# A change to a kernel

A Trainium2 kernel in Tile. Each change is traced through the code before it is run; then its result is given, and at the end why.

## The inputs

From the reference program:

~~~python
kernel_name = 'mk_sandwich_d2_jaxref_r8_67a172'
~~~

The reference program's inputs, by name, type and shape:

~~~text
L0_attn_x: float32 [16, 256, 128]
L0_attn_wq: float32 [128, 128]
L0_attn_wkv: float32 [256, 128]
L0_attn_wo: float32 [128, 128]
L0_attn_gamma: float32 [128]
L0_attn_beta: float32 [128]
L0_ffn_in_proj_w: float32 [384, 128]
L0_ffn_in_proj_b: float32 [384]
L0_ffn_out_w: float32 [128, 128]
L0_ffn_out_b: float32 [128]
L0_ffn_ln1_g: float32 [128]
L0_ffn_ln1_b: float32 [128]
L0_ffn_router_w: float32 [8, 128]
L0_ffn_router_b: float32 [8]
L0_ffn_w1: float32 [8, 128, 128]
L0_ffn_b1: float32 [8, 128]
L0_ffn_w2: float32 [8, 128, 128]
L0_ffn_b2: float32 [8, 128]
L0_ffn_ln2_g: float32 [128]
L0_ffn_ln2_b: float32 [128]
L1_attn_ln_g: float32 [128]
L1_attn_ln_b: float32 [128]
L1_attn_W_in: float32 [128, 256]
L1_attn_conv_w: float32 [128, 1, 4]
L1_attn_conv_b: float32 [128]
L1_attn_dt_w: float32 [128, 128]
L1_attn_dt_b: float32 [128]
L1_attn_B_w: float32 [128, 16]
L1_attn_C_w: float32 [128, 16]
L1_attn_log_A: float32 [128]
L1_attn_D_param: float32 [128]
L1_attn_W_out: float32 [128, 128]
L1_ffn_w1_w: float32 [512, 128]
L1_ffn_w1_s: float32 [512]
L1_ffn_w2_w: float32 [512, 128]
L1_ffn_w2_s: float32 [512]
L1_ffn_h1_w: float32 [512, 512]
L1_ffn_h1_s: float32 [512]
L1_ffn_h2_w: float32 [512, 512]
L1_ffn_h2_s: float32 [512]
L1_ffn_w3_w: float32 [128, 512]
L1_ffn_w3_s: float32 [128]
~~~

## The kernel

This version passes the check below. Parts that the changes do not touch are left out, as marked.

~~~python
import math
from contextlib import ExitStack, contextmanager
import concourse.bass as bass
import concourse.tile as tile
from concourse import mybir
from concourse.masks import make_identity
from concourse._compat import with_exitstack
F32 = mybir.dt.float32
F32R = mybir.dt.float32r
I32 = mybir.dt.int32
BF16 = mybir.dt.bfloat16
AF = mybir.ActivationFunctionType
ALU = mybir.AluOpType
AX = mybir.AxisListType
PSUM = bass.MemoryType.PSUM
P = 128
NS = 16
# ... lines 18 to 20 left out
NE = 8
DS = 16
KC = 4
G = 4
NG = NS // G
GN = G * P
EPS = 1e-5
BIG = 1e30
BK = 32
def bc(ap, dims):
    return bass.AP(ap.tensor, ap.offset, [list(ap.ap[0])] + [list(d) for d in dims])
@with_exitstack
def sandwich_kernel(ctx: ExitStack, tc: tile.TileContext, I: dict, out: bass.AP):
    nc = tc.nc
    V, S, PL, PE = nc.vector, nc.scalar, nc.gpsimd, nc.tensor
    x = I["x"]
    const = ctx.enter_context(tc.tile_pool(name="const", bufs=1))
    w_pool = [None]
    small = ctx.enter_context(tc.tile_pool(name="small", bufs=4))
    ps_mm = ctx.enter_context(tc.tile_pool(name="ps_mm", bufs=5, space=PSUM))
    ps_sc = ctx.enter_context(tc.tile_pool(name="ps_sc", bufs=2, space=PSUM))
    ps_x = ctx.enter_context(tc.tile_pool(name="ps_x", bufs=1, space=PSUM))
    def mm_tile():
        return ps_mm.tile([P, GN], F32, tag="mm", name="mm")
# ... lines 45 to 51 left out
    X = const.tile([P, 2, NS, P], F32, name="X")
# ... lines 53 to 57 left out
    ident = const.tile([P, P], F32, name="ident")
# ... lines 59 to 61 left out
    def load(name, shape=None, src=None, q=None, pool=None):
        pool = pool or w_pool[0]
        src = I[name] if src is None else src
        t = pool.tile(list(shape or src.shape), F32, name="c_" + name)
        (q or nc.sync).dma_start(out=t, in_=src)
        return t
    def load_row(name):
        n = I[name].shape[0]
        return load(name, [P, n], I[name].partition_broadcast(P))
    def load_col(name):
        return load(name, [P, 1], I[name].rearrange("(p o) -> p o", o=1))
    def pool(name, bufs=1, side="left", space=None):
        kw = {} if space is None else {"space": space}
        return tc.tile_pool(name=name, bufs=bufs, side=side, reuse_waits="tile", **kw)
    def weave(jobs, every=1, newest_first=False):
        jobs, active, t = list(jobs), [], 0
        while jobs or active:
            if jobs and t % every == 0:
                active.append(jobs.pop(0))
            for g in active[::-1] if newest_first else list(active):
                try:
                    next(g)
                except StopIteration:
                    active.remove(g)
            t += 1
            yield
    def run(jobs, done):
        jobs = list(jobs)
        while jobs:
            for job in list(jobs):
                name, before, g = job
                if done.issuperset(before):
                    mark = next(g, 0)
                    done.add(name if mark == 0 else mark)
                    if mark == 0:
                        jobs.remove(job)
    def keep(v, base, ch, pattern):
        PL.affine_select(
            out=v, in_=v, compare_op=ALU.is_ge, fill=0.0, base=base, pattern=pattern, channel_multiplier=ch
        )
    def row(t, n=G):
        return bc(t, [[0, n], [1, P]])
    def moments(st, n, rs=None):
        m, var, t, r = (small.tile([P, n], F32, tag=f"{x}{n}", name=f"{x}{n}") for x in ("mom", "var", "tmp", "rs"))
        rs = r if rs is None else rs
        V.tensor_tensor(t, st[:, :, 1], st[:, :, 4], ALU.subtract)
# ... lines 108 to 112 left out
        PL.tensor_scalar(rs, var, 1.0, EPS, ALU.mult, ALU.add)
        PL.tensor_tensor(rs, rs, mhalf[:, :n], ALU.pow)
        return m, var, rs
    def stats(src):
        n = len(src)
        st = small.tile([P, n, 6], F32, tag=f"st{n}", name="st")
        for i in range(n):
            V.bn_stats(st[:, i, :], src[i])
        if n > 4:
            return moments(st, n)
        mv = small.tile([P, n, 2], F32, tag=f"mv{n}", name="mv")
        for i in range(n):
            V.bn_aggr(mv[:, i, :], st[:, i, :])
        rs = small.tile([P, n], F32, tag=f"rs{n}", name="rs")
        PL.tensor_scalar(rs, mv[:, :, 1], 1.0, EPS, ALU.mult, ALU.add)
        PL.tensor_tensor(rs, rs, mhalf[:, :n], ALU.pow)
        return mv[:, :, 0], mv[:, :, 1], rs
    def apply_norm(dst, src, m, k, on_act=False):
        n = len(src)
        if on_act:
            nm = small.tile([P, n], F32, tag=f"nm{n}", name="nm")
            V.scalar_tensor_tensor(nm, m, -1.0, k, ALU.mult, ALU.mult)
        for i in range(n):
            if on_act:
                S.activation(dst[:, i, :], src[i], AF.Identity, bias=nm[:, i : i + 1], scale=k[:, i : i + 1])
            else:
                V.tensor_scalar(dst[:, i, :], src[i], m[:, i : i + 1], k[:, i : i + 1], ALU.subtract, ALU.mult)
    def blocks(t):
        return [t[:, i, :] for i in range(t.shape[1])]
    def norm(dst, src, on_act=False):
        m, _, rs = stats(blocks(src))
        apply_norm(dst, blocks(src), m, rs, on_act)
    def affine(t, g_row, b_row):
        PL.tensor_tensor(t, t, row(g_row), ALU.mult)
        PL.tensor_tensor(t, t, row(b_row), ALU.add)
    def transposed(src):
        ps = mm_tile()
        for i in range(G):
            PE.transpose(ps[:, i * P : (i + 1) * P], src[:, i, :], ident)
# ... lines 152 to 154 left out
    def flat(t):
        return t.rearrange("p g d -> p (g d)")
    def residual(c, g, y, src=None):
        xs = X[:, c, g * G : (g + 1) * G, :]
        norm(y, y if src is None else src, on_act=True)
        PL.tensor_tensor(xs, xs, y, ALU.add)
    def block_mask(pool, size):
        t = pool.tile([P, P // size], F32, name="of_block")
        PL.memset(t, 1.0)
        keep(t, 0, 1, [[-size, P // size]])
        keep(t, size - 1, -1, [[size, P // size]])
        return t
    def head_mask(pool):
        heads = pool.tile([P, 2, 8], F32, name="heads")
        PL.memset(heads, 1.0)
        keep(heads, 0, 1, [[-64, 2], [-HD, 8]])
        keep(heads, HD - 1, -1, [[64, 2], [HD, 8]])
        t = pool.tile([P, 8], F32, name="of_head")
        V.tensor_reduce(t, heads.rearrange("p r h -> p h r"), AX.X, ALU.max)
        return t
    def block_ident(pool):
        one = pool.tile([P, BK], F32, name="id32")
        V.tensor_reduce(one, ident.rearrange("p (r i) -> p i r", i=BK), AX.X, ALU.max)
        four = pool.tile([P, 4, BK], BF16, name="id4")
        V.tensor_copy(four, bc(one, [[0, 4], [1, BK]]))
        return one, four
    qk_scale = 1.0 / math.sqrt(HD)
# ... lines 182 to 187 stand in the diff
    TW = {"tw1T": (1, 4 * P), "tw2T": (1, 4 * P), "th1T": (4, 4 * P), "th2T": (4, 4 * P), "tw3T": (4, P)}
    def tern_src(n):
        return I[n].rearrange("(k p) o -> p k o", p=P)
    tmp = ExitStack()
    tmp_pool = tmp.enter_context(pool("tmp"))
    raw = tmp_pool.tile([P, 3 * GN + 8 * GN], F32, name="raw")
    o = 0
    for n, (k, w) in TW.items():
        for i in range(0, k, max(1, GN // w)):
            nc.sync.dma_start(
                out=raw[:, o : o + GN].rearrange("p (k o) -> p k o", o=w), in_=tern_src(n)[:, i : i + GN // w, :]
            )
            o += GN
    of_block = block_mask(const, BK)
    of_head = head_mask(const)
    id32, id4 = block_ident(const)
    early = const.tile([P, 1], F32, name="early")
    V.tensor_reduce(early, id32[:, 0:WIN], AX.X, ALU.max)
    oow_f = tmp_pool.tile([P, 4, QW], F32, name="oow_f")
    PL.memset(oow_f, 1.0)
    keep(oow_f, 0, 1, [[-BK, 4], [0, QW]])
    keep(oow_f, BK - 1, -1, [[BK, 4], [0, QW]])
    keep(oow_f, -1, -1, [[BK, 4], [1, QW]])
    keep(oow_f, WIN, 1, [[-BK, 4], [-1, QW]])
    oow1 = tmp_pool.tile([P, QW], F32, name="oow1")
    V.tensor_reduce(oow1, oow_f.rearrange("p r q -> p q r"), AX.X, ALU.max)
    oow = const.tile([P, QW], BF16, name="oow")
    V.tensor_scalar(oow, oow1, 1.0, BIG, ALU.subtract, ALU.mult)
    ahead = [None] * NG
    def first_stats(g):
        tiles = [X[:, c, g * G + i, :] for c in range(2) for i in range(G)]
        m, _, rs = stats(tiles)
        ahead[g] = [(m[:, c * G : (c + 1) * G], rs[:, c * G : (c + 1) * G]) for c in range(2)]
    for g in range(NG):
        first_stats(g)
    bits = const.tile([P, 1], I32, name="bits")
    any_bit = raw[:, 0:GN].bitcast(I32)
    for i in range(1, 11):
        V.tensor_tensor(any_bit, any_bit, raw[:, i * GN : (i + 1) * GN].bitcast(I32), ALU.bitwise_or)
    V.tensor_scalar(any_bit, any_bit, 0xFFF, None, ALU.bitwise_and)
    V.tensor_reduce(bits[:, 0:1], any_bit, AX.X, ALU.max)
    rest = const.tile([P, 2], F32, name="rest")
    V.tensor_copy(rest[:, 0:1], bits[:, 0:1])
    ps = mm_tile()
    PE.transpose(ps[0:1, :P], rest[:, 0:1], ident)
    V.tensor_reduce(rest[0:1, 1:2], ps[0:1, :P], AX.X, ALU.max)
    V.tensor_copy(bits[0:1, 0:1], rest[0:1, 1:2])
    tmp.close()
    with_rest = nc.values_load(bits[0:1, 0:1], min_val=0, max_val=0xFFF)
    def layers(exact):
        done = set()
        stacks = {n: ExitStack() for n in ("w", "a", "b", "h0", "m", "c", "d")}
        B_w = C_w = C_rep = W_in = W_out = conv_b = D_col = conv_w = dtB_w = dt_b = elsewhere = gamma = beta = half_of = inT = outT = in_b = ln_g = ln_b = m_in = m_out = m_same = mg = negA = s1 = s2 = sh1 = sh2 = s3 = same = same_block = x_b = None
        wc = stacks["w"].enter_context(pool("wc"))
        ag, ad = (stacks["a"].enter_context(pool(n, b)) for n, b in (("ag", 2), ("ad", 3)))
        bh0 = stacks["h0"].enter_context(pool("bh0", 1, "right"))
        ba = stacks["h0"].enter_context(pool("ba", 2, "right"))
        carry = ag.tile([P, NS // 2, 4, 2, HD], F32, name="carry", bufs=1)
        def scores(qe, kT, tau, s, r):
            rows = slice(r * 64, (r + 1) * 64)
            ps = sc_tile()[:, : 8 * QW].rearrange("p (h q) -> p h q", q=QW)
            PE.matmul(
                ps,
                lhsT=id4.rearrange("p j i -> p (j i)"),
                rhs=bc(oow, [[0, 8], [1, QW]]),
# ... lines 253 to 267 left out
            S.activation(tau[:, o : o + 8 * QW], ps.rearrange("p h q -> p (h q)"), AF.Sigmoid, scale=qk_scale)
# ... lines 269 to 280 left out
        def gather(ps, msgT, c, pair):
            m1 = ad.tile([P, 2, 4, 8, HD], F32, tag="m1", name="m1", bufs=2)
# ... lines 283 to 285 left out
            else:
                first = m1[:, 0, :, 0::4, :]
# ... lines 288 to 292 left out
        def front(c, g, u):
            n0 = g * G
# ... lines 295 to 297 left out
            m, rs = ahead[g][c]
# ... lines 299 to 357 left out
        def tail(c, g, u):
# ... lines 359 to 363 left out
            m, _, rs = stats(blocks(y))
# ... lines 365 to 368 left out
            m, _, rs = stats(blocks(y))
            yield
            apply_norm(y, blocks(y), m, rs, on_act=True)
            xs = X[:, c, g * G : (g + 1) * G, :]
            PL.tensor_tensor(xs, xs, y, ALU.add)
            yield
        def window_attention():
            index = [(c, g) for c in range(2) for g in range(NG)]
# ... lines 377 to 386 left out
            before = None
            for n in range(2 * len(units) + 1):
# ... lines 389 to 411 left out
                before = now
# ... lines 413 to 420 left out
        xb_h, xT_h = [], []
        def cross_tiles(pool):
            xb_h.append(pool.tile([P, NS, P], F32, name="xb"))
            xT_h.append(pool.tile([P, P, NS], F32, name="xTh"))
        cross_tiles(bh0)
        def cross_front(c, g):
            n0 = g * G
            xin = [X[:, c, n0 + i, :] for i in range(G)]
            m, _, rs = stats(xin)
# ... lines 430 to 474 left out
        def cross_scores(u, r):
            if r == 0:
                u["at"] = ba.tile([P, 2, 2, 8, BK], F32, tag="at", name="at")
# ... lines 478 to 509 left out
        def cross_values(u):
            at, ve = u["at"], u["ve"]
# ... lines 512 to 548 left out
        def cross_attention():
# ... lines 550 to 552 left out
            for n in range(16 + 2):
# ... lines 554 to 556 left out
                if n + 1 < 16:
                    if n == 7:
                        while not done.issuperset([("K", 1, g) for g in range(NG)]):
# ... lines 560 to 565 left out
                yield ("X", 0) if n == 9 else None
# ... lines 567 to 574 left out
        def constants():
            nonlocal B_w, C_w, C_rep, W_in, W_out, conv_b, D_col, conv_w, dtB_w, dt_b, elsewhere, gamma, beta, half_of, inT, outT, in_b, ln_g, ln_b, m_in, m_out, m_same, mg, negA, s1, s2, sh1, sh2, s3, same, same_block, x_b
            w_pool[0] = wc
            gamma, beta = load_row("gamma"), load_row("beta")
            inT, outT = load("inT"), load("outT")
            in_b = load("in_b", [P, 3], I["in_b"].rearrange("(k p) -> p k", p=P))
            x_b = load_row("out_b")
            ln_g, ln_b = load_col("ln_g"), load_col("ln_b")
            W_in = load("W_in")
            conv_w = load("conv_w")
            conv_b, D_col = load_col("conv_b"), load_col("D")
            dt_b = load_row("dt_b")
            dtB_w = wc.tile([P, P + DS], F32, name="dtB_w")
            nc.sync.dma_start(out=dtB_w[:, 0:P], in_=I["dt_w"])
            nc.sync.dma_start(out=dtB_w[:, P:], in_=I["B_w"])
            B_w, C_w = load("B_w"), load("C_w")
            W_out = load("W_out")
            s1, s2, sh1, sh2 = (load(n) for n in ("s1", "s2", "sh1", "sh2"))
            s3 = load_col("s3")
            negA = load_row("log_A")
            for _ in range(6):
                yield
            bv = ag.tile([P, P], F32, name="bv", bufs=1)
            V.tensor_copy(bv, bc(in_b[:, 2:3], [[0, P]]))
            ps = mm_tile()
# ... lines 600 to 602 left out
            V.tensor_copy(same_block, bc(of_block, [[1, 4], [0, HD]]))
            half_of = wc.tile([P, 2], F32, name="half_of")
            V.tensor_reduce(half_of, id32.rearrange("p (a b) -> p a b", b=NS), AX.X, ALU.max)
            elsewhere = wc.tile([P, 2, NS], BF16, name="elsewhere")
            V.tensor_scalar(elsewhere, bc(half_of, [[1, 2], [0, NS]]), 1.0, BIG, ALU.subtract, ALU.mult)
# ... lines 608 to 610 left out
            S.activation(negA, negA, AF.Exp)
            V.tensor_scalar(negA, negA, -1.0, None, ALU.mult)
            min_f = ag.tile([P, 4, P], F32, name="min_f", bufs=1)
            mout_f = ag.tile([P, 4 * 64 + P], F32, name="mout_f", bufs=1)
# ... lines 615 to 618 left out
            for i, h in enumerate(HALF):
                nb, w = P // (2 * h), 2 * h
                if h > 1:
                    v = min_f[:, i, :].rearrange("p (b x) -> p b x", x=w)
                    keep(v, -1, 1, [[-w, nb], [-1, w]])
                    keep(v, h - 1, -1, [[w, nb], [0, w]])
                v = mout_f[:, 64 * i : 64 * i + 64].rearrange("p (b y) -> p b y", y=h)
                keep(v, -h, 1, [[-w, nb], [0, h]])
                keep(v, h, -1, [[w, nb], [1, h]])
                v = mg[:, i, :].rearrange("p (b y) -> p b y", y=h)
                keep(v, 0, 1, [[-w, nb], [0, h]])
                keep(v, h - 1, -1, [[w, nb], [0, h]])
            v = min_f[:, 3, :].rearrange("p (n x) -> p n x", x=TS)
            keep(v, -1, 1, [[-TS, 8], [-1, TS]])
            keep(v, TS - 1, -1, [[TS, 8], [0, TS]])
            v = mout_f[:, 256:].rearrange("p (n x) -> p n x", x=TS)
            keep(v, 0, 1, [[-TS, 8], [0, TS]])
            keep(v, 0, -1, [[TS, 8], [1, TS]])
            same = wc.tile([P, 8], F32, name="same")
            PL.memset(same, 1.0)
            keep(same, 0, 1, [[-TS, 8]])
            keep(same, TS - 1, -1, [[TS, 8]])
            m_in = wc.tile([P, 4, P], F32R, name="m_in")
            m_out = wc.tile([P, 4 * 64 + P], F32R, name="m_out")
            m_same = wc.tile([P, 8, TS], F32R, name="m_same")
            V.tensor_copy(flat(m_in), flat(min_f))
            V.tensor_copy(m_out, mout_f)
            V.tensor_copy(m_same, bc(same, [[1, 8], [0, TS]]))
            C_rep = wc.tile([P, 8, DS], F32, name="C_rep")
            V.tensor_copy(C_rep, bc(C_w, [[0, 8], [1, DS]]))
            C_rep = flat(C_rep)
# ... lines 650 to 672 stand in the diff
            V.tensor_scalar(is_hi[:, 1:2], is_hi[:, 0:1], -1.0, 1.0, ALU.mult, ALU.add)
            V.tensor_copy(b2p, b2)
# ... lines 675 to 692 stand in the diff
                    else:
# ... lines 694 to 725 stand in the diff
            of_e = [[1, NS], [0, NE]]
            V.tensor_tensor(
                pb, ps[:, : NS * NE].rearrange("p (i e) -> p i e", e=NE), bc(rout_b, [[0, NS], [1, NE]]), ALU.add
            )
            V.tensor_reduce(r1, pb, AX.X, ALU.max)
            V.tensor_tensor(pb, pb, bc(r1, of_e), ALU.subtract)
            S.activation(flat(pb), flat(pb), AF.Exp)
            yield
            V.tensor_reduce(r1, pb, AX.X, ALU.add)
            V.reciprocal(r1, r1)
            V.tensor_tensor(pb, pb, bc(r1, of_e), ALU.mult)
            for i in range(NS):
                V.max(v[:, i, :], pb[:, i, :])
            second = bc(v[:, 0, 1:2], [[8, NS], [0, NE]])
            V.tensor_tensor(gt, pb, second, ALU.is_gt)
            V.tensor_tensor(q, pb, second, ALU.is_equal)
            V.tensor_reduce(r1, gt, AX.X, ALU.add)
            V.tensor_tensor_scan(flat(cnt), flat(after_first), flat(q), 0.0, ALU.mult, ALU.add)
            V.tensor_tensor(cnt, cnt, bc(r1, of_e), ALU.add)
# ... lines 745 to 802 stand in the diff
        def third_part():
            nonlocal b2, bg, bd, x_tail, states, rs_h
            stacks["h0"].close()
            b2, bg, bd = (stacks["c"].enter_context(pool(n, b, "right")) for n, b in (("b2", 2), ("bg", 1), ("bd", 1)))
            x_tail = b2.tile([P, NS, KC - 1], F32, name="x_tail", bufs=1)
            states = b2.tile([P, 2, P], F32, name="states", bufs=1)
            rs_h = [b2.tile([P, NS], F32, name=f"rs_h{c}", bufs=1) for c in range(2)]
            PL.memset(x_tail, 0.0)
            yield
        def ssm_in(c, g):
            n0 = g * G
            if g % 2 == 0:
                for of, t in ((xs_q, "xs"), (sz_q, "sz")):
                    of[c, g // 2] = b2.tile([P, 8, P], F32, tag=t, name=t)
            xin = [X[:, c, n0 + i, :] for i in range(G)]
            m, var, rs = stats(xin)
            V.tensor_copy(rs_h[c][:, n0 : n0 + G], rs)
            k = small.tile([P, G], F32, tag="k4", name="k4")
            V.tensor_tensor(k, rs, rs, ALU.mult)
# ... lines 822 to 824 left out
            V.tensor_tensor(k, k, rs, ALU.mult)
            yield
            xl = bg.tile([P, G, P], F32, tag="xl", name="xl", bufs=1)
            apply_norm(xl, xin, m, k)
# ... lines 829 to 831 left out
            S.activation(flat(xT), ps, AF.Identity, bias=ln_b, scale=ln_g)
            yield
            xp = bg.tile([P, G, KC - 1 + P], F32, tag="xp", name="xp")
            ps = mm_tile()
            PE.matmul(ps, lhsT=W_in[:, 0:P], rhs=flat(xT), start=True, stop=True)
            PL.tensor_copy(xp[:, :, 0 : KC - 1], x_tail[:, n0 : n0 + G, :])
            S.copy(xp[:, :, KC - 1 :], ps.rearrange("p (g t) -> p g t", t=P))
            if c == 0:
                PL.tensor_copy(x_tail[:, n0 : n0 + G, :], xp[:, :, P : P + KC - 1])
            ps = mm_tile()
            PE.matmul(ps, lhsT=W_in[:, P : 2 * P], rhs=flat(xT), start=True, stop=True)
            th = bg.tile([P, GN], F32, tag="th", name="th")
            S.activation(th, ps, AF.Tanh)
            V.scalar_tensor_tensor(flat(sz_q[c, g // 2][:, n0 % 8 : n0 % 8 + G, :]), th, 1.0, ps, ALU.add, ALU.mult)
# ... lines 846 to 850 left out
            th = bg.tile([P, GN], F32, tag="th", name="th")
            S.activation(th, flat(cv), AF.Tanh)
# ... lines 853 to 863 left out
        def ssm_quad(c, quad, q):
            sz = sz_q[c, q][:, :, quad * 64 : quad * 64 + 64]
            xs = xs_q[c, q][:, quad * 4 : quad * 4 + 4, :]
            xs_k = flat(xs)
            pd = [sc_tile() for _ in range(2)]
            v = bd.tile([P, 2, 2, P], F32, tag="sp_v", name="sp_v")
            for i in range(4):
                o = pd[i // 2][:, (i % 2) * 144 : (i % 2) * 144 + 144]
                PE.matmul(o, lhsT=xs[:, i, :], rhs=dtB_w, start=True, stop=True)
                if i % 2:
                    V.tensor_tensor(
                        v[:, i // 2], bc(pd[i // 2], [[144, 2], [1, P]]), bc(dt_b, [[0, 2], [1, P]]), ALU.add
                    )
            v = v.rearrange("p a b d -> p (a b d)")
            Bm = bd.tile([P, 4, 8, DS], F32, tag="Bm", name="Bm", bufs=2)
            for i in range(2):
                V.tensor_tensor(
                    Bm[:, 2 * i : 2 * i + 2, :, :],
                    bc(pd[i][:, P:], [[144, 2], [0, 8], [1, DS]]),
                    bc(same, [[0, 2], [1, 8], [0, DS]]),
                    ALU.mult,
                )
            ps = mm_tile()
            PE.matmul(ps[0:DS, :], lhsT=B_w, rhs=xs_k, start=True, stop=True)
            BT = bd.tile([DS, 4, P], F32, tag="BT", name="BT")
            S.copy(flat(BT), ps[0:DS, :])
            ps = mm_tile()
            PE.matmul(ps, lhsT=C_rep, rhs=xs_k, start=True, stop=True)
            CT = bd.tile([DS, 4, P], F32, tag="CT", name="CT")
            S.copy(flat(CT), ps[0:DS, :])
            Cm = bd.tile([P, 4, P], F32, tag="Cm", name="Cm", bufs=2)
            V.tensor_tensor(
                Cm.rearrange("p k (n t) -> p k n t", t=TS),
                ps.rearrange("p (k n t) -> p k n t", n=8, t=TS),
                bc(same, [[0, 4], [1, 8], [0, TS]]),
# ... lines 899 to 901 left out
            e, w, ln = (bd.tile([P, GN], F32, tag=t, name=t) for t in ("sp_e", "sp_w", "sp_ln"))
# ... lines 903 to 951 left out
            E = bd.tile([P, 4, 384], F32, tag="E", name="E")
# ... lines 953 to 969 left out
            first = c == 0 and quad == 0
# ... lines 971 to 1009 left out
        def ssm_out(c, g):
            n0 = g * G
# ... lines 1012 to 1021 left out
            m, _, rs = stats(blocks(y))
            yield
            apply_norm(y, blocks(y), m, rs, on_act=True)
            xs = X[:, c, n0 : n0 + G, :]
            PL.tensor_tensor(xs, xs, y, ALU.add)
            yield
        d1 = None
        def fourth_part():
            nonlocal d1
            stacks["m"].close()
            d1 = stacks["d"].enter_context(pool("d1"))
            yield
        def ffn(c, g):
            n0 = g * G
            xin = [X[:, c, n0 + i, :] for i in range(G)]
            m, _, rs = stats(xin)
            yield
            xn = g_tile(d1, "xn")
            apply_norm(xn, xin, m, rs)
            yield
            ps = transposed(xn)
            if exact:
                xh, xl = (d1.tile([P, GN], F32R, tag=t, name=t) for t in ("xh", "xl"))
                S.copy(xh, ps)
                V.tensor_tensor(xl, ps, xh.bitcast(F32), ALU.subtract)
                parts = [[xh, xl]]
            else:
                xT = g_tile(d1, "xT")
                S.copy(flat(xT), ps)
                parts = [[flat(xT)]]
            yield
            def product(ps, w, o, parts):
                n = len(parts) * len(parts[0])
                i = 0
                for k, xs in enumerate(parts):
                    for xp in xs:
                        PE.matmul(ps, lhsT=w[:, k, o * P : (o + 1) * P], rhs=xp, start=(i == 0), stop=(i == n - 1))
                        i += 1
            def layer(tag, bufs, unit, parts):
                if exact:
                    hi, lo = (d1.tile([P, 4, GN], F32R, tag=tag + t, name=tag + t, bufs=bufs) for t in "hl")
                    for o in range(4):
                        f = d1.tile([P, GN], F32, tag="f", name="f", bufs=2)
                        unit(o, f, parts)
                        if o % 2:
                            V.tensor_copy(hi[:, o, :], f)
                            PL.tensor_tensor(lo[:, o, :], f, hi[:, o, :].bitcast(F32), ALU.subtract)
                        else:
                            S.copy(hi[:, o, :], f)
                            V.tensor_tensor(lo[:, o, :], f, hi[:, o, :].bitcast(F32), ALU.subtract)
                    return [[hi[:, k, :], lo[:, k, :]] for k in range(4)]
                f = d1.tile([P, 4, GN], F32, tag=tag + "h", name=tag, bufs=bufs)
# ... lines 1074 to 1076 left out
            def gate(o, f, parts):
                pa, pb = mm_tile(), mm_tile()
                product(pa, tw["tw1T"], o, parts)
                product(pb, tw["tw2T"], o, parts)
                a = d1.tile([P, GN], F32, tag="a", name="a")
                S.activation(a, pa, AF.Tanh, scale=s1[:, o : o + 1])
                V.scalar_tensor_tensor(a, a, 1.0, pa, ALU.add, ALU.mult)
                V.scalar_tensor_tensor(f, pb, s2[:, o : o + 1], a, ALU.mult, ALU.mult)
            def hidden(wn, sc):
                def unit(o, f, parts):
                    ps = mm_tile()
                    product(ps, tw[wn], o, parts)
                    S.activation(f, ps, AF.Gelu, scale=sc[:, o : o + 1])
# ... lines 1090 to 1092 left out
            yield ("F2", c, g)
# ... lines 1094 to 1100 left out
            ps = mm_tile()
            product(ps, tw["tw3T"], 0, parts)
            yT = g_tile(d1, "xT")
            S.activation(flat(yT), ps, AF.Identity, scale=s3)
            yield
            ps = transposed(yT)
            po = blocks(ps.rearrange("p (j c) -> p j c", c=P))
            m, _, rs = stats(po)
            yield
            y = g_tile(d1, "y")
            apply_norm(y, po, m, rs, on_act=True)
            xs = X[:, c, n0 : n0 + G, :]
            PL.tensor_tensor(xs, xs, y, ALU.add)
            nc.sync.dma_start(
                out=out[n0 : n0 + G, c * P : (c + 1) * P, :].rearrange("n t d -> t n d"),
                in_=X[:, c, n0 : n0 + G, :],
            )
            yield
        groups = [(c, g) for c in range(2) for g in range(NG)]
        quads = [("Q", c, q, i) for c in range(2) for q in range(2) for i in range(2)]
        jobs = [("W", (), window_attention()), ("C", (), constants())]
# ... lines 1122 to 1142 stand in the diff
    with tc.If(with_rest < 1) as is_exact:
        layers(True)
    with is_exact.Else():
        layers(False)
def _arrays(d):
    import numpy as np
    f = lambda name: np.asarray(d[name])
    wkv = f("L0_attn_wkv").reshape(NH, 2, HD, P)
    a, b, s, t = "L0_attn_", "L0_ffn_", "L1_attn_", "L1_ffn_"
    got = {
        "x": f(a + "x"),
        "wqT": f(a + "wq").T,
        "wkT": wkv[:, 0].reshape(P, P).T,
        "wvT": wkv[:, 1].reshape(P, P).T,
        "woT": f(a + "wo").T,
        "gamma": f(a + "gamma"),
        "beta": f(a + "beta"),
        "inT": f(b + "in_proj_w").T,
        "in_b": f(b + "in_proj_b"),
        "outT": f(b + "out_w").T,
        "out_b": f(b + "out_b"),
        "ln1_g": f(b + "ln1_g"),
        "ln1_b": f(b + "ln1_b"),
        "ln2_g": f(b + "ln2_g"),
# ... lines 1167 to 1175 stand in the diff
        "W_in": f(s + "W_in"),
        "conv_w": f(s + "conv_w").reshape(P, KC),
        "conv_b": f(s + "conv_b"),
        "dt_w": f(s + "dt_w"),
        "dt_b": f(s + "dt_b"),
        "B_w": f(s + "B_w"),
        "C_w": f(s + "C_w"),
        "log_A": f(s + "log_A"),
        "D": f(s + "D_param"),
        "W_out": f(s + "W_out"),
        "tw1T": f(t + "w1_w").T,
        "tw2T": f(t + "w2_w").T,
        "th1T": f(t + "h1_w").T,
        "th2T": f(t + "h2_w").T,
        "tw3T": f(t + "w3_w").T,
        "s1": f(t + "w1_s").reshape(4, P).T,
        "s2": f(t + "w2_s").reshape(4, P).T,
        "sh1": f(t + "h1_s").reshape(4, P).T,
        "sh2": f(t + "h2_s").reshape(4, P).T,
        "s3": f(t + "w3_s"),
    }
    return {k: np.ascontiguousarray(v) for k, v in got.items()}
def kernel(**inputs):
    import concourse.bacc as bacc
    from concourse.bass_utils import run_bass_kernel_spmd
# ... lines 1201 to 1205 left out
    out = nc.dram_tensor("out_0", (NS, 2 * P, P), F32, kind="ExternalOutput").ap()
# ... lines 1207 to 1210 left out
~~~

## The check

Each version is built for the chip and then run in the instruction-level simulator with its race detector on. The run must end, and the outputs must be finite and agree with the reference within bounds. A version can fail by a data race, a semaphore race, a deadlock, NaN or inf, wrong values, a read of memory that it has not written, or a refusal by the build. The simulator fills memory that was never written with NaN and refuses most reads of bytes that still belong to an earlier tile. Tile gives a tile its slot at its first write; tiles of one tag take their slots in the order in which the code first writes them, while other ready work may be reordered; a deadlock over slots is found when the kernel is built.

## Change 1, to the kernel above

~~~diff
--- before.py
+++ after.py
@@ -182,6 +182,7 @@
     QW = BK + WIN
     QS = P + WIN
     TS = 16
+    NT = NS + NE - 2
     HALF = (8, 4, 2, 1)
     w_pool[0] = const
     wqT, wkT, wvT, woT = (load(n, q=nc.scalar) for n in ("wqT", "wkT", "wvT", "woT"))
@@ -650,23 +651,21 @@
             yield
         def second_part():
             nonlocal tw_pool, wm, bh1, bm
-            nonlocal routT, rout_b, ln1_g, ln1_b, ln2_g, ln2_b, w1T, w2T, b1T, b2p, of_expert, after_first
+            nonlocal routT, rout_b, ln1_g, ln1_b, ln2_g, ln2_b, b1, b2p, after_first, after_first_n, earlier, ones, iota, row_f, h_dram, o_dram
             stacks["a"].close()
             tw_pool = stacks["b"].enter_context(pool("tw"))
             wm, bh1, bm = (stacks["m"].enter_context(pool(n, b)) for n, b in (("wm", 1), ("bh1", 1), ("bm", 2)))
             cross_tiles(bh1)
             w_pool[0] = wm
             routT, rout_b = load("routT"), load_row("rout_b")
-            ln1_g, ln1_b = load_col("ln1_g"), load_col("ln1_b")
+            ln1_g, ln1_b = load_row("ln1_g"), load_row("ln1_b")
             ln2_g, ln2_b = load_row("ln2_g"), load_row("ln2_b")
-            w1T = load("w1T", [P, NE, P], I["w1T"].rearrange("e i o -> i e o"), nc.gpsimd)
-            w2T = load("w2T", [P, NE, P], I["w2T"].rearrange("e i o -> i e o"), nc.gpsimd)
-            b1T = load("b1T")
+            b1 = load("b1")
             b2 = wm.tile([2 * NE, P], F32, name="b2")
             for i in range(2):
                 nc.gpsimd.dma_start(out=b2[i * NE : (i + 1) * NE, :], in_=I["b2"])
             b2p = wm.tile([2 * NE, P], F32R, name="b2p")
-            b2l = wm.tile([2 * NE, P], F32, name="b2l")
+            b2l = wm.tile([2 * NE, P], F32, tag="once", name="b2l")
             is_hi = wm.tile([2 * NE, 2], F32, name="is_hi")
             PL.memset(is_hi, 1.0)
             keep(is_hi[:, 0:1], NE - 1, -1, [[0, 1]])
@@ -675,18 +674,41 @@
             V.tensor_tensor(b2l, b2, b2p.bitcast(F32), ALU.subtract)
             V.tensor_scalar(b2l, b2l, is_hi[:, 1:2], None, ALU.mult)
             V.scalar_tensor_tensor(b2p, b2p.bitcast(F32), is_hi[:, 0:1], b2l, ALU.mult, ALU.add)
-            of_expert = wm.tile([NE, NE, P], BF16, name="of_expert")
-            V.tensor_copy(of_expert, bc(ident[0:NE, 0:NE], [[1, NE], [0, P]]))
             after_first = wm.tile([P, NS, NE], F32, name="after_first")
             PL.memset(after_first, 1.0)
             PL.memset(after_first[:, :, 0:1], 0.0)
+            after_first_n = wm.tile([P, NE, NS], F32, name="after_first_n")
+            PL.memset(after_first_n, 1.0)
+            PL.memset(after_first_n[:, :, 0:1], 0.0)
+            earlier_f = wm.tile([P, P], F32, tag="once", name="earlier_f")
+            PL.memset(earlier_f, 1.0)
+            keep(earlier_f, -1, -1, [[1, P]])
+            earlier = wm.tile([P, P], BF16, name="earlier")
+            V.tensor_copy(earlier, earlier_f)
+            ones = wm.tile([P, P], BF16, name="ones")
+            V.memset(ones, 1.0)
+            iota_i = wm.tile([P, P], I32, tag="once", name="iota_i")
+            PL.iota(iota_i, [[1, P]], base=0, channel_multiplier=0)
+            iota = wm.tile([P, P], BF16, name="iota")
+            V.tensor_copy(iota, iota_i)
+            of_row = wm.tile([P, 1], I32, name="of_row")
+            PL.iota(of_row, [[0, 1]], base=0, channel_multiplier=1)
+            row_f = wm.tile([P, 2], F32, name="row_f")
+            V.tensor_copy(row_f[:, 0:1], of_row)
+            V.tensor_scalar(of_row, of_row, NE - 1, None, ALU.bitwise_and)
+            V.tensor_copy(row_f[:, 1:2], of_row)
+            h_dram, o_dram = (
+                [stacks["m"].enter_context(tc.tile_pool(name=f"{n}{c}", bufs=1, space=bass.MemoryType.DRAM)).tile(
+                    [k * P, P], F32, name=f"{n}{c}") for c in range(2)]
+                for n, k in (("hd", NS), ("od", NT))
+            )
             yield
         def ternary():
             for n, (k, o) in TW.items():
                 w = tw[n] = tw_pool.tile([P, k, o], F32R if exact else F32, name="w_" + n)
                 for i in range(k):
                     if exact:
-                        t = bm.tile([P, 4 * P], F32, tag="raw", name="raw")[:, :o]
+                        t = bm.tile([P, 4 * P], F32, tag="raw", name="raw", bufs=1)[:, :o]
                         nc.sync.dma_start(out=t, in_=tern_src(n)[:, i, :])
                         yield
                         PL.tensor_copy(w[:, i, :], t)
@@ -694,32 +716,36 @@
                         nc.sync.dma_start(out=w[:, i, :], in_=tern_src(n)[:, i, :])
         tw_pool = wm = bh1 = bm = None
         tw = {}
-        routT = rout_b = ln1_g = ln1_b = ln2_g = ln2_b = w1T = w2T = b1T = b2p = of_expert = after_first = None
-        hT_h, mask_h = {}, {}
-        def before_experts(c, g):
+        routT = rout_b = ln1_g = ln1_b = ln2_g = ln2_b = b1 = b2p = after_first = after_first_n = None
+        earlier = ones = iota = row_f = h_dram = o_dram = None
+        slot_h, from_h, of_h, b1_h, hot_h = {}, {}, {}, {}, {}
+        def h_rows(c, g):
+            return h_dram[c][g * GN : (g + 1) * GN, :].rearrange("(n p) d -> p n d", p=P)
+        def before_experts(c, g, logits):
             n0 = g * G
             ps = mm_tile()
             for i in range(G):
                 PE.matmul(ps[:, i * P : (i + 1) * P], lhsT=xT_h[c][:, :, n0 + i], rhs=outT, start=True, stop=True)
-            h = bm.tile([P, G, P], F32, tag="h", name="h")
-            V.tensor_tensor(h, ps.rearrange("p (n d) -> p n d", d=P), xb_h[c][:, n0 : n0 + G, :], ALU.add)
+            h = xb_h[c][:, n0 : n0 + G, :]
+            V.tensor_tensor(h, ps.rearrange("p (n d) -> p n d", d=P), h, ALU.add)
             m, _, rs = stats(blocks(h))
             yield
-            apply_norm(h, blocks(h), m, rs)
+            for i in range(G):
+                V.scalar_tensor_tensor(h[:, i, :], h[:, i, :], m[:, i : i + 1], ln1_g, ALU.subtract, ALU.mult)
+                V.scalar_tensor_tensor(h[:, i, :], h[:, i, :], rs[:, i : i + 1], ln1_b, ALU.mult, ALU.add)
+            nc.sync.dma_start(out=h_rows(c, g), in_=h)
             yield
             ps = transposed(h)
-            hT = hT_h[c, g] = bm.tile([P, GN], F32, tag="hT", name="hT", bufs=NG + 1)
-            S.activation(hT, ps, AF.Identity, bias=ln1_b, scale=ln1_g)
+            hT = bm.tile([P, GN], F32, tag="hsT", name="hT", bufs=2)
+            S.copy(hT, ps)
+            for i in range(G):
+                o = (n0 + i) * NE
+                PE.matmul(logits[:, o : o + NE], lhsT=hT[:, i * P : (i + 1) * P], rhs=routT, start=True, stop=True)
         def route(c):
-            yield from weave([before_experts(c, g) for g in range(NG)])
-            ps = mm_tile()
-            for i in range(NS):
-                PE.matmul(
-                    ps[:, i * NE : (i + 1) * NE], lhsT=hT_h[c, i // G][:, i % G * P : (i % G + 1) * P], rhs=routT,
-                    start=True, stop=True,
-                )
+            ps = ps_x.tile([P, GN], F32, tag="acc", name="logits")
+            yield from weave([before_experts(c, g, ps) for g in range(NG)])
             pb, q, gt, sel, cnt, v = (
-                small.tile([P, NS, NE], F32, tag="r_" + n, name="r_" + n, bufs=1)
+                bm.tile([P, NS, NE], F32, tag="r_" + n, name="r_" + n, bufs=1)
                 for n in ("pb", "q", "gt", "sel", "cnt", "v")
             )
             r1 = small.tile([P, NS], F32, tag="r1", name="r1")
@@ -745,58 +771,157 @@
             V.scalar_tensor_tensor(sel, cnt, 2.0, q, ALU.is_le, ALU.mult)
             V.tensor_tensor(sel, sel, gt, ALU.add)
             V.tensor_tensor_scan(flat(cnt), flat(after_first), flat(sel), 0.0, ALU.mult, ALU.add)
-            mask = mask_h[c] = small.tile([P, NS, 2, NE], F32, tag="mask", name="mask", bufs=1)
-            for k in range(2):
-                V.scalar_tensor_tensor(mask[:, :, k, :], cnt, 2.0, sel, ALU.is_equal, ALU.mult)
-            yield
-        def experts(c, g):
+            mask = bm.tile([P, NS, NE], BF16, tag="mask", name="mask", bufs=1)
+            V.scalar_tensor_tensor(mask, cnt, 2.0, sel, ALU.is_equal, ALU.mult)
+            yield
+            mask_e = mask.rearrange("p n e -> p e n")
+            ps = mm_tile()
+            PE.matmul(ps[:, 0:P], lhsT=earlier, rhs=mask_e, start=True, stop=True)
+            PE.matmul(ps[:, P : 2 * P], lhsT=ones, rhs=mask_e, start=True, stop=True)
+            upto, all_n = (ps[:, i * P : (i + 1) * P] for i in range(2))
+            at = bm.tile([P, NE, NS], F32, tag="r_at", name="r_at", bufs=1)
+            V.tensor_tensor_scan(flat(at), flat(after_first_n), all_n, 0.0, ALU.mult, ALU.add)
+            ti = bm.tile([P, NE], I32, tag="r_ti", name="r_ti", bufs=1)
+            V.tensor_scalar(ti, bc(at[:, 0, NS - 1 :], [[NS, NE]]), P - 1.0, None, ALU.add)
+            V.tensor_scalar(ti, ti, 7, None, ALU.logical_shift_right)
+            te = bm.tile([P, 2, NE], F32, tag="r_te", name="r_te", bufs=1)
+            V.tensor_copy(te[:, 0, :], ti)
+            V.tensor_tensor_scan(te[:, 1, :], bc(after_first[:, 0, 1:2], [[0, NE]]), te[:, 0, :], 0.0, ALU.mult, ALU.add)
+            V.tensor_tensor(flat(at), flat(at), all_n, ALU.subtract)
+            V.tensor_tensor(flat(at), flat(at), upto, ALU.add)
+            V.tensor_tensor(te[:, 0, :], te[:, 1, :], te[:, 0, :], ALU.subtract)
+            V.scalar_tensor_tensor(at, bc(te[:, 0, :], [[1, NE], [0, NS]]), float(P), at, ALU.mult, ALU.add)
+            V.tensor_tensor(at, at, mask_e, ALU.mult)
+            V.tensor_reduce(r1, at.rearrange("p e n -> p n e"), AX.X, ALU.add)
+            slot = slot_h[c] = small.tile([P, NS], I32, tag="slot", name="slot", bufs=2)
+            V.tensor_copy(slot, r1)
+            ge = bm.tile([P, NT, NE], F32, tag="r_ge", name="r_ge", bufs=1)
+            V.tensor_tensor(ge, bc(iota, [[1, NT], [0, NE]]), bc(te[:, 1, :], [[0, NT], [1, NE]]), ALU.is_ge)
+            et = bm.tile([P, NT], F32, tag="r_et", name="r_et", bufs=1)
+            V.tensor_reduce(et, ge, AX.X, ALU.add)
+            V.tensor_scalar(et, et, NE - 1.0, None, ALU.min)
+            of = of_h[c] = small.tile([1, NT], I32, tag="of", name="of", bufs=2)
+            V.tensor_copy(of, et[0:1, :])
+            hot = hot_h[c] = small.tile([2 * NE, NT], F32R, tag="hot", name="hot", bufs=2)
+            V.tensor_scalar(hot, et[: 2 * NE, :], row_f[: 2 * NE, 1:2], None, ALU.is_equal)
+            yield
+            lh = bm.tile([P, 2, NS], I32, tag="r_lh", name="r_lh", bufs=1)
+            V.tensor_scalar(lh[:, 0, :], slot, P - 1, None, ALU.bitwise_and)
+            V.tensor_scalar(lh[:, 1, :], slot, 7, None, ALU.logical_shift_right)
+            lhb = bm.tile([P, 2, NS], BF16, tag="r_lhb", name="r_lhb", bufs=1)
+            V.tensor_copy(lhb, lh)
+            place = bm.tile([P, NS, P], BF16, tag="place", name="place", bufs=1)
+            V.tensor_tensor(place, bc(iota, [[0, NS], [1, P]]), bc(lhb[:, 0, :], [[1, NS], [0, P]]), ALU.is_equal)
+            number = bm.tile([P, 2, NS, NT], BF16, tag="number", name="number", bufs=1)
+            in_tile = number[:, 0]
+            V.tensor_tensor(in_tile, bc(iota, [[0, NS], [1, NT]]), bc(lhb[:, 1, :], [[1, NS], [0, NT]]), ALU.is_equal)
+            V.tensor_tensor(number[:, 1], in_tile, bc(iota, [[1, NS], [0, NT]]), ALU.mult)
+            V.tensor_scalar(in_tile, in_tile, row_f[:, 0:1], None, ALU.mult)
+            ps = mm_tile()
+            PE.matmul(ps[:, P : P + NT], lhsT=b1, rhs=hot[:NE, :].bitcast(F32), start=True, stop=True)
+            bias = b1_h[c] = small.tile([P, NT], F32, tag="b1", name="b1", bufs=2)
+            V.tensor_copy(bias, ps[:, P : P + NT])
+            ps = mm_tile()
+            po = ps[:, : 2 * NT].rearrange("p (k t) -> p k t", t=NT)
+            for i in range(NS):
+                PE.matmul(po, lhsT=place[:, i, :], rhs=number[:, 0:2, i, :], start=(i == 0), stop=(i == NS - 1))
+            low = bm.tile([P, NT], F32, tag="r_low", name="r_low", bufs=1)
+            V.tensor_copy(low, po[:, 0, :])
+            fr = from_h[c] = small.tile([P, NT], I32, tag="from", name="from", bufs=2)
+            V.scalar_tensor_tensor(fr, po[:, 1, :], float(P), low, ALU.mult, ALU.add)
+            yield
+        def rows_of(index):
+            return bass.IndirectOffsetOnAxis(ap=index, axis=0)
+        def experts(c):
+            def tiles(k):
+                return range(4 * k, min(4 * k + 4, NT))
+            def tokens(k):
+                hs = bm.tile([P, G, P], F32, tag="hs", name="hs", bufs=3)
+                for j, t in enumerate(tiles(k)):
+                    PL.indirect_dma_start(
+                        out=hs[:, j, :], out_offset=None, in_=h_dram[c], in_offset=rows_of(from_h[c][:, t : t + 1])
+                    )
+                return hs
+            def weights(k):
+                ws = []
+                for t in tiles(k):
+                    e = nc.sync.value_load(of_h[c][0:1, t : t + 1], min_val=0, max_val=NE - 1)
+                    w = bm.tile([P, 2, P], F32, tag="wt", name="wt", bufs=8)
+                    nc.sync.dma_start(out=w, in_=I["w12"][bass.ds(e, 1)].rearrange("a i k o -> i (a k) o"))
+                    ws.append(w)
+                return ws
+            def first(hs, ws, k):
+                n = len(ws)
+                ps = mm_tile()
+                for j in range(n):
+                    PE.transpose(ps[:, j * P : (j + 1) * P], hs[:, j, :], ident)
+                hT = bm.tile([P, GN], F32, tag="hsT", name="hsT", bufs=2)
+                S.copy(hT[:, : n * P], ps[:, : n * P])
+                yield
+                ps = mm_tile()
+                he = bm.tile([P, G, P], F32, tag="he", name="he", bufs=2)
+                for j in range(n):
+                    PE.matmul(
+                        ps[:, j * P : (j + 1) * P], lhsT=ws[j][:, 0, :], rhs=hT[:, j * P : (j + 1) * P],
+                        start=True, stop=True,
+                    )
+                    b = b1_h[c][:, 4 * k + j : 4 * k + j + 1]
+                    S.activation(he[:, j, :], ps[:, j * P : (j + 1) * P], AF.Gelu, bias=b)
+                yield
+                ps = mm_tile()
+                for j in range(n):
+                    o, t = ps[:, j * P : (j + 1) * P], 4 * k + j
+                    PE.matmul(o, lhsT=he[:, j, :], rhs=ws[j][:, 1, :], start=True, stop=False)
+                    PE.matmul(o, lhsT=bc(hot_h[c][:, t : t + 1], [[0, P]]), rhs=b2p, start=False, stop=True)
+                oe = bm.tile([P, G, P], F32, tag="oe", name="oe", bufs=2)
+                S.copy(flat(oe)[:, : n * P], ps[:, : n * P])
+                nc.sync.dma_start(
+                    out=o_dram[c][4 * k * P : (4 * k + n) * P, :].rearrange("(n p) d -> p n d", p=P), in_=oe[:, :n, :]
+                )
+                yield
+            n = (NT + 3) // 4
+            hs, ws = [tokens(0)], [weights(0)]
+            yield
+            hs.append(tokens(1))
+            active = []
+            for k in range(n):
+                if k + 2 < n:
+                    hs.append(tokens(k + 2))
+                active.append(first(hs[k], ws[k], k))
+                for r in range(2):
+                    for a in list(active):
+                        if next(a, 0) == 0:
+                            active.remove(a)
+                    if r == 0 and k + 1 < n:
+                        ws.append(weights(k + 1))
+                    yield
+            while active:
+                for a in list(active):
+                    if next(a, 0) == 0:
+                        active.remove(a)
+                yield
+        def after_experts(c, g):
             n0 = g * G
-            hT = hT_h[c, g]
-            ps = mm_tile()
+            h = bm.tile([P, G, P], F32, tag="h", name="h")
+            nc.sync.dma_start(out=h, in_=h_rows(c, g))
+            og = bm.tile([P, G, P], F32, tag="og", name="og")
             for i in range(G):
-                PE.transpose(
-                    ps[: 2 * NE, i * P : (i + 1) * P], mask_h[c][:, n0 + i].rearrange("p k e -> p (k e)"), ident
+                PL.indirect_dma_start(
+                    out=og[:, i, :], out_offset=None, in_=o_dram[c],
+                    in_offset=rows_of(slot_h[c][:, n0 + i : n0 + i + 1]),
                 )
-            mT = bm.tile([2 * NE, GN], F32R, tag="mT", name="mT")
-            S.copy(mT, ps[: 2 * NE, :])
-            off = bm.tile([NE, GN], BF16, tag="off", name="off")
-            V.tensor_scalar(off, ps[:NE, :], 1.0, BIG, ALU.subtract, ALU.mult)
-            yield
-            acc = ps_x.tile([P, GN], F32, tag="acc", name="acc")
-            before = []
-            for r in range(NE // 2 + 1):
-                hes = []
-                for e in range(2 * r, 2 * r + 2) if r < NE // 2 else ():
-                    ps = mm_tile()
-                    PE.matmul(ps, lhsT=w1T[:, e, :], rhs=hT, start=True, stop=False)
-                    PE.matmul(ps, lhsT=of_expert[:, e, :], rhs=off, start=False, stop=True)
-                    he = bm.tile([P, GN], F32, tag="he", name="he", bufs=4)
-                    S.activation(he, ps, AF.Gelu, bias=b1T[:, e : e + 1])
-                    hes.append((e, he))
-                if r == 1:
-                    PE.matmul(acc, lhsT=b2p, rhs=mT, start=True, stop=False)
-                for e, he in before:
-                    PE.matmul(acc, lhsT=w2T[:, e, :], rhs=he, start=False, stop=(e == NE - 1))
-                before = hes
-                if r < NE // 2:
-                    yield ("E3", c, g) if r == NE // 2 - 1 else None
-            V.tensor_tensor(hT, hT, acc, ALU.add)
-            yield
-            ps = mm_tile()
-            for i in range(G):
-                PE.transpose(ps[:, i * P : (i + 1) * P], hT[:, i * P : (i + 1) * P], ident)
-            y = bm.tile([P, G, P], F32, tag="h", name="y")
-            po = blocks(ps.rearrange("p (n d) -> p n d", d=P))
-            m, _, rs = stats(po)
-            yield
-            apply_norm(y, po, m, rs)
-            affine(y, ln2_g, ln2_b)
-            yield
-            m, _, rs = stats(blocks(y))
-            yield
-            apply_norm(y, blocks(y), m, rs, on_act=True)
+            yield
+            V.tensor_tensor(og, og, h, ALU.add)
+            m, _, rs = stats(blocks(og))
+            yield
+            apply_norm(og, blocks(og), m, rs)
+            affine(og, ln2_g, ln2_b)
+            yield
+            m, _, rs = stats(blocks(og))
+            yield
+            apply_norm(og, blocks(og), m, rs, on_act=True)
             xs = X[:, c, n0 : n0 + G, :]
-            PL.tensor_tensor(xs, xs, y, ALU.add)
+            PL.tensor_tensor(xs, xs, og, ALU.add)
             yield
         b2 = bg = bd = x_tail = states = rs_h = None
         xs_q, sz_q = {}, {}
@@ -1122,21 +1247,21 @@
         jobs += [(("K", c, g), [("A", c, g)] + ["2"] * c, cross_front(c, g)) for c, g in groups]
         jobs += [("2", ["W", "C"], second_part()), ("X", [("K", 0, g) for g in range(NG)], cross_attention()), ("T", ["2"], ternary())]
         jobs += [(("R", 0), ["2", ("X", 0)], route(0)), (("R", 1), ["X", ("R", 0)], route(1))]
-        for n, (c, g) in enumerate(groups):
-            before = [("E3",) + groups[n - 1]] if n else []
-            jobs.append((("E", c, g), [("R", c)] + before, experts(c, g)))
+        for c in range(2):
+            jobs.append((("S", c), [("R", c)], experts(c)))
+            jobs += [(("E", c, g), [("S", c)], after_experts(c, g)) for g in range(NG)]
         jobs.append(("3", ["X", ("R", 0)], third_part()))
         for c, g in groups:
-            before = [("O", 0, g // 2 * 2 + i) for i in range(2)] if c else []
-            jobs.append((("I", c, g), ["3", ("E", c, g)] + before, ssm_in(c, g)))
+            needs = [("O", 0, g // 2 * 2 + i) for i in range(2)] if c else []
+            jobs.append((("I", c, g), ["3", ("E", c, g)] + needs, ssm_in(c, g)))
         for n, (_, c, q, i) in enumerate(quads):
-            before = [("Q3",) + quads[n - 1][1:]] if n else []
-            jobs.append((quads[n], [("I", c, 2 * q), ("I", c, 2 * q + 1)] + before, ssm_quad(c, i, q)))
+            needs = [("Q3",) + quads[n - 1][1:]] if n else []
+            jobs.append((quads[n], [("I", c, 2 * q), ("I", c, 2 * q + 1)] + needs, ssm_quad(c, i, q)))
         jobs += [(("O", c, g), [("Q", c, g // 2, 1)], ssm_out(c, g)) for c, g in groups]
         jobs.append(("4", ["T"] + [("E", 1, g) for g in range(NG)], fourth_part()))
         for n, (c, g) in enumerate(groups):
-            before = [("F2",) + groups[n - 1]] if n else []
-            jobs.append((("F", c, g), ["4", ("O", c, g)] + before, ffn(c, g)))
+            needs = [("F2",) + groups[n - 1]] if n else []
+            jobs.append((("F", c, g), ["4", ("O", c, g)] + needs, ffn(c, g)))
         run(jobs, done)
         for n in ("d", "b", "w", "c"):
             stacks[n].close()
@@ -1167,9 +1292,8 @@
         "ln2_b": f(b + "ln2_b"),
         "routT": f(b + "router_w").T,
         "rout_b": f(b + "router_b"),
-        "w1T": f(b + "w1").transpose(0, 2, 1),
-        "w2T": f(b + "w2").transpose(0, 2, 1),
-        "b1T": f(b + "b1").T,
+        "w12": np.stack([f(b + "w1").transpose(0, 2, 1), f(b + "w2").transpose(0, 2, 1)], axis=2),
+        "b1": f(b + "b1"),
         "b2": f(b + "b2"),
         "ln_g": f(s + "ln_g"),
         "ln_b": f(s + "ln_b"),
~~~

### Trace

1. The diff, hunk by hunk.
- Hunk 1: adds `NT = NS + NE - 2` = 22.
- Hunk 2 (`second_part`): `ln1_g`, `ln1_b` become rows; `w1T`, `w2T`, `b1T` go, `b1` [8,128] is loaded; `b2l` joins tag "once" in `wm` (bufs 1).
- Hunk 3: `of_expert` goes; new `after_first_n`, `earlier`, `ones`, `iota`, `of_row`, `row_f`; DRAM tiles `hd{c}` [2048,128] and `od{c}` [2816,128]; tag "raw" gets bufs=1.
- Hunk 4: `before_experts` works in place on `xb_h[c]`, stores to `h_dram`, writes logits into the `ps_x` tile "acc"; the routing tiles move to `bm`.
- Hunk 5: `route` computes `slot`, `of`, `hot`, `bias`, `fr`; `experts(c)` gathers rows, loads "wt" by register, writes `o_dram`; `after_experts` gathers back.
- Hunk 6: jobs ("S", c) and ("E", c, g).
- Hunk 7: host arrays `w12` [8,128,2,128] and `b1`.

2. Tag "once". `b2l` is last read by the `scalar_tensor_tensor` into `b2p`, `earlier_f` by the copy to `earlier`, `iota_i` by the copy to `iota`. Each reader precedes the next first write, so one slot suffices. `keep(earlier_f, -1, -1, [[1, P]])` keeps j − p − 1 ≥ 0, so as `lhsT` it counts partitions p < m.

3. Logits in one bank. Sixteen matmuls write columns `(n0 + i) * NE`, 0 to 127, each with start and stop. The Trainium skill, "PSUM — Partial Sum Buffer", states that a first matmul clears bits and leaves data, so earlier columns survive until the `V.tensor_tensor(pb, ...)` read. Route 1 follows route 0, and that read releases the single slot.

4. Is 22 tiles enough? The mask has at most one expert per token: `sel` holds two ones unless probabilities misbehave, and `cnt == 2` picks the second. The counts sum to 2048. Tiles total (2048 + padding)/128 with padding at most 8·127 = 1016 and a multiple of 128, so at most 896, which gives 23 tiles. That worst case needs nearly every count just past a multiple of 128. With random counts the padding averages about 512, about 20 tiles; 23 has small probability. `NT` = 22 is one short of the bound, data dependent, and unlikely to be met.

5. Slot arithmetic. `upto[m,(e,n)]` counts earlier partitions, `all_n` all partitions. The scan with `after_first_n` restarts at n = 0 per expert, so `at[:, e, 15]` is the expert total. `bc(at[:, 0, NS-1:], [[NS, NE]])` reads offsets 15, 31, …, 127. Total 260 gives (260+127)>>7 = 3 tiles. `te[:,1]` is the inclusive sum, its multiplier being `after_first[:, 0, 1:2]` = 1. `at − all_n + upto + 128·start` is a unique rank. `et[t]` counts experts whose end is ≤ t, clamped to 7. Sound.

6. Inverse map. `lhb` holds values ≤ 127 and ≤ 21, exact in bf16. `number[:,1]` = in_tile·n is written before `in_tile` is scaled by the partition number, in program order on VectorE. `fr` = 128·n + p, matching `h_rows`, "(n p) d". Empty slots give row 0, which is written. `fr` takes one PSUM input, since `low` was copied out. The sixteen matmuls form one group over 44 columns in their own `mm_tile`.

7. DRAM traffic. `experts(c)` begins after ("R", c), by which point all four `h_rows` stores are traced; the gather names the whole `h_dram[c]` tile, so Tile orders it after them. Groups k = 0..4 store 4 tiles and k = 5 stores tiles 20 and 21, so rows 0 to 2815 of `o_dram[c]` are all written before ("E", c, g) starts.

8. Slot counts, by hand. `first(k)` is advanced at (k, r0), (k, r1), (k+1, r0), and removed at (k+1, r1).
- "hs", bufs 3: `tokens(k+2)` is written at the top of trip k; hs[k−1] was last read at (k−1, r0). Three live.
- "wt", bufs 8: `weights(k+1)` is traced at (k, r0) after the active loop, where `first(k−1)` has just issued its `ws[j][:, 1, :]` matmuls. Live: 4 of k and 4 of k+1. At k = 4: 4 + 2.
- "he", bufs 2: written at (k, r1), read at (k+1, r0).
- "oe", bufs 2: read at once by its store.

9. Do `experts(0)` and `experts(1)` overlap? No job edge forbids it, and overlap would ask up to six "hs" and sixteen "wt" slots. `experts(0)` lasts 1 + 12 + 2 rounds after ("R", 0). ("R", 1) needs "X" and ("R", 0). ("X", 0) is marked at n = 9 and the loop runs to n = 17, at least 8 more rounds; the yields per trip are left out. Route 0 itself lasts weave (four jobs, three steps, about 7 rounds) plus about 4 yields, about 11 or 12. Route 1 then takes the same, starting no earlier than `experts(0)`. So `experts(1)` starts no earlier than about round 12 of `experts(0)`, at k = 5. By then no further `tokens(0‑chunk)` are pending, `weights(5)` (2 tiles) is live, ws[4] ends at (5, r0); `weights(0)` of c = 1 needs 4, total 6 ≤ 8. "hs" of c = 0 are all consumed at (5, r0). If the X loop has more yields, the gap only grows. No slot cycle appears. "hsT" is shared with `before_experts(1, ·)`, but each such tile of `before_experts` is written and read within one step.

10. Operand legality. `PE.matmul(..., lhsT=bc(hot_h[c][:, t:t+1], [[0, P]]), rhs=b2p)` is F32R on both sides, K = 16, with a step‑0 stationary operand, accumulating after an fp32 matmul; the group's start clears bits of the bank only after the previous j's group has stopped. `hot` is written as F32R by VectorE, as `b2p` is. The `b1` matmul reads `hot[:NE]` bitcast to F32, N = 22. `V.tensor_scalar(ti, ..., P - 1.0, ALU.add)` and `fr` write I32 from exact integers; the shifts and ANDs are I32 to I32. Indirect DMAs issue from GpSimd, cast‑free. On a zero‑step stationary operand, `value_load` inside `tc.If`, and the 44 register loads per branch, the Trainium skill does not say.

11. In‑place `h`. `xb_h[0]` lives in `bh0`, closed in `third_part` after "X" and ("R", 0); its last uses, the store and the transposes, lie inside route 0. `after_experts` rereads `h` from DRAM. Residual `og + h` equals the former `hT + acc`, with b2 added through `hot`.

12. SBUF. In `bm`, per partition: hs 6, wt 8, hsT 4, he 4, oe 4, h 4, og 4, place 4, raw 2, routing about 6.5 KiB: about 46 KiB. Before: raw 4, h 4, hT 10, mT 4, off 2, he 8 = 32 KiB. `wm` loses w1T 4, w2T 4, of_expert 2 and gains about 2.5; `small` loses about 3. Net growth is near 4 KiB; the total cannot be formed from the printed lines.

13. Weighing. No fault is certain. Possible ones, by order met: a build refusal for space or for an operand of step 10, a slot cycle if step 9's timing is tighter, overflow past 22 tiles. The riskiest new access is the gather from `o_dram[c]`, closed by `jobs += [(("E", c, g), [("S", c)], ...` and the full stores of step 7. The forecast is a pass, with build refusal the main alternative.

Verdict before the run: it passes the check (chance of passing: 57 in 100).

### Result

The version deadlocked.

~~~text
DeadlockException: Deadlock detected!
Tile xp_5860 (needed by I-5863, InstTensorCopy from kernel.py::962) is waiting for a slot of tag 'xp' (without tag= or offset=, a tile's tag is its name) of pool 'bg' (bufs=1); all of that tag's slots are held by xp_5844.
Tile og_5154 (needed by I-5157, InstDMACopy from kernel.py::909) is waiting for a slot of tag 'og' (without tag= or offset=, a tile's tag is its name) of pool 'bm' (bufs=2); all of that tag's slots are held by og_5124, og_5139.
Tile h_6559 (needed by I-6560, InstDMACopy from kernel.py::906) is waiting for a slot of tag 'h' (without tag= or offset=, a tile's tag is its name) of pool 'bm' (bufs=2); all of that tag's slots are held by h_5152, h_5167.
Tile wt_5809 (needed by I-5810, InstDMACopy from kernel.py::850) is waiting for a slot of tag 'wt' (without tag= or offset=, a tile's tag is its name) of pool 'bm' (bufs=8); all of that tag's slots are held by wt_5505, wt_5516, wt_5527, wt_5538, wt_5675, wt_5686, wt_5697, wt_5708.
Tile hs_5942 (needed by I-5945, InstDMACopy from kernel.py::841) is waiting for a slot of tag 'hs' (without tag= or offset=, a tile's tag is its name) of pool 'bm' (bufs=3); all of that tag's slots are held by hs_5476, hs_5634, hs_5768.
If the tiles on a line above must be live at the same time, raise bufs= for their tag or give some of them another tag.
  line 1331, in kernel: with tile.TileContext(nc) as tc:
~~~

## Trying a fix

The message puts og_5154 behind og_5124 and og_5139, both slots of `og`. The new job line starts all four `after_experts(0, g)` once ("S", 0) is done, so `run` traces their first steps in one round: four `og`, where `bm` has two. Group 0 frees og_5124 only at its add into `X`, after its second `stats`. That call's `st4` follows in tag order group 2's first `st4`, which needs og_5154: a cycle. h_5152 and h_5167 are stuck with groups 2 and 3; the lines of `xp`, `wt`, `hs` and h_6559 likely follow through `stats` and `mm`. xp_5844 and xp_5860 show `ssm_in` bunched too. Raising bufs would leave that bunching. The change dropped the ("E3",) chain; each E job must again wait for its predecessor.

~~~diff
--- before.py
+++ after.py
@@ -1250,5 +1250,7 @@
         for c in range(2):
             jobs.append((("S", c), [("R", c)], experts(c)))
-            jobs += [(("E", c, g), [("S", c)], after_experts(c, g)) for g in range(NG)]
+            for g in range(NG):
+                needs = [("E",) + groups[c * NG + g - 1]] if c * NG + g else []
+                jobs.append((("E", c, g), [("S", c)] + needs, after_experts(c, g)))
         jobs.append(("3", ["X", ("R", 0)], third_part()))
         for c, g in groups:
~~~

With the chain only one group holds `h` and `og`, and its second `stats` waits for no later group. E jobs end five rounds apart, against four between the old starts, so `ssm_in` is spread again over its single-buffered tags. No space is added and the job graph stays acyclic. Left are a cycle between `experts(1)` and `ssm_in`, and faults the deadlock hid: races on the DRAM tiles, operand refusals or wrong values. A pass is more likely than not. Chance of passing: 72 in 100.

The patched version passed the check.

The run confirms that a chain between the E jobs lets the kernel build and pass; the patched version was not run on a chip. The patch cures the cycle but adds more order than two slots need. "must again wait for its predecessor" is too strong: waiting two groups back keeps to two `og`. Nor is the old chain restored as it was: it waited only for the predecessor's `("E3", c, g)` mark, while the patch waits for the predecessor's end. "only one group holds" is false too: the next group's loads may take the second slot. The bunching of `ssm_in` is only inferred, since parts of its code are left out.

## Why change 1 failed

The deciding rule comes from the check's statement: tiles of one tag are first written in code order. No line of the message names the closing edge through `st4`; it is read from the code. Before the change, the `("E3",) + groups[n - 1]` edge staggered the groups, so that a group's later `stats` was not traced behind the first writes of groups still waiting for a slot.

On a chip. The build stops while the instructions are being ordered, so no program exists and nothing reaches a chip.

The trace in hindsight. Step 8, "Slot counts, by hand", covered "hs", "wt", "he" and "oe" and never visited "h" and "og" in `after_experts`. Step 1 reduced hunk 6 to "jobs ("S", c) and ("E", c, g)" and did not list the removed E3 edge. Step 13 quoted the faulty jobs line as a closing line, reading it only for DRAM order. `("bm", 2)`, NG = 4 and the single prerequisite `[("S", c)]` were enough to show four "og" tiles asking for two slots.

Step 9's conclusion "No slot cycle appears" is false. It weighed only `experts(0)` against `experts(1)` and `before_experts`, and left out the four `after_experts` jobs that ask for slots of the same pool.

Step 4 is also false: "`NT` = 22 is one short of the bound". `cnt == 2` cannot hold at e = 0, since `cnt` is at most 1 there, so at most seven experts receive tokens. Padding is at most 7·127 = 889, hence 768 as a multiple of 128, giving (2048 + 768)/128 = 22 tiles. `NT` is no fault in either version, and the "overflow past 22 tiles" that step 13 lists cannot occur.

To carry over. When a change removes or loosens the prerequisites that stagger interleaved generator jobs, count how many jobs can be in progress at once, whether or not they start in the same round, and compare their long-lived tiles with the `bufs` of each tag. If they exceed it, check whether a slot holder, before it frees its slot, must write a tile of a shared tag that comes in code order after a waiting job's write of that tag, where that write itself needs the slot.
